# A change to a kernel

A Trainium2 kernel in raw Bass. Each change is traced through the code before it is run; then its result is given, and at the end why.

## The inputs

From the reference program:

~~~python
kernel_name = 'mk_perceiver_d2_seqx_r4_37ab73'
~~~

The reference program's inputs, by name, type and shape:

~~~text
x: float32 [16, 64, 256]
ctx_1024: float32 [16, 1024, 256]
mask_1x1xSxS2_bk0: bool [1, 1, 64, 1024]
L0_xattn_Wq: float32 [256, 256]
L0_xattn_bq: float32 [256]
L0_xattn_Wk: float32 [256, 256]
L0_xattn_bk: float32 [256]
L0_xattn_Wv: float32 [256, 256]
L0_xattn_bv: float32 [256]
L0_xattn_Wo: float32 [256, 256]
L0_xattn_bo: float32 [256]
L0_attn_Wq: float32 [1024, 256]
L0_attn_Wk: float32 [1024, 256]
L0_attn_Wv: float32 [1024, 256]
L0_attn_Wo: float32 [256, 1024]
L0_attn_q_gamma: float32 [64]
L0_attn_q_beta: float32 [64]
L0_attn_k_gamma: float32 [64]
L0_attn_k_beta: float32 [64]
L0_ffn_weights: float32 [256, 256]
L0_ffn_scale: float32 [256]
L0_ffn_bias: float32 [256]
L1_xattn_Wq: float32 [256, 256]
L1_xattn_bq: float32 [256]
L1_xattn_Wk: float32 [256, 256]
L1_xattn_bk: float32 [256]
L1_xattn_Wv: float32 [256, 256]
L1_xattn_bv: float32 [256]
L1_xattn_Wo: float32 [256, 256]
L1_xattn_bo: float32 [256]
L1_attn_ln1_g: float32 [256]
L1_attn_ln1_b: float32 [256]
L1_attn_ln2_g: float32 [256]
L1_attn_ln2_b: float32 [256]
L1_attn_rms_in_w: float32 [256]
L1_attn_Wq: float32 [256, 256]
L1_attn_Wk: float32 [256, 256]
L1_attn_Wv: float32 [256, 512]
L1_attn_conv_q_w: float32 [256, 4]
L1_attn_conv_k_w: float32 [256, 4]
L1_attn_conv_v_w: float32 [512, 4]
L1_attn_Wa: float32 [256, 4]
L1_attn_dt_bias: float32 [4]
L1_attn_A_log: float32 [4]
L1_attn_Wb: float32 [256, 4]
L1_attn_Wg: float32 [256, 512]
L1_attn_o_norm_w: float32 [128]
L1_attn_Wo: float32 [512, 256]
L1_attn_W2: float32 [256, 256]
L1_attn_b2: float32 [256]
L1_ffn_W1: float32 [8, 256, 1024]
L1_ffn_b1: float32 [8, 1024]
L1_ffn_W2: float32 [8, 1024, 256]
L1_ffn_b2: float32 [8, 256]
L1_ffn_Wr: float32 [256, 8]
L1_ffn_br: float32 [8]
~~~

## The kernel

This version passes the check below. Parts that the changes do not touch are left out, as marked.

~~~python
import concourse.bass as bass
from concourse import mybir
from contextlib import ExitStack, contextmanager
import numpy as np
F32 = mybir.dt.float32
BF16 = mybir.dt.bfloat16
U8 = mybir.dt.uint8
U32 = mybir.dt.uint32
ALU = mybir.AluOpType
ACT = mybir.ActivationFunctionType
AXX = mybir.AxisListType.X
P = 128
B, S, D = 16, 64, 256
SK = 1024
N = B * S
NT = N // P
KC = D // P
# ... lines 18 to 25 left out
NU = 2 * NMORE + 2
T_HI, T_GE, T_U, T_NU, NTAB = NBLK, 2 * NBLK, 2 * NBLK + NMORE, 2 * NBLK + NMORE + NU, 2 * NBLK + NMORE + 2 * NU
HA, DA = 16, 64
QKV = HA * DA
HG, KD, VD = 4, 64, 128
# ... lines 31 to 36 stand in the diff
    at = 0
    for name, n in (("a_bq", 2), ("a_bk", 2), ("a_bv", 2), ("b_qg", 1), ("b_qb", 1), ("b_kg", 1), ("b_kb", 1),
                    ("d_bq", 2), ("d_bk", 2), ("d_bv", 2), ("e_g2", 2), ("e_b2", 2),
                    ("e_cw", 32), ("f_b1", 64)):
        COLS[name] = (at, n)
        at += n
    COLS["_"] = (at, 0)
    at = 0
    for name, n in (("a_bo", 256), ("c_scale", 256), ("c_bias", 256), ("d_bo", 256), ("e_g1", 256), ("e_b1", 256),
                    ("e_rms", 256), ("e_w2b", 256), ("e_on", 128), ("e_dt", 4), ("e_alog", 4), ("f_b2", 2048),
# ... lines 47 to 58 left out
        ctx.taken = taken
# ... lines 60 to 62 left out
def stage_semaphore(nc, ctx, name):
    ctx.taken.append(nc.alloc_semaphore(name))
# ... lines 65 to 67 left out
    s.stats, s.mv, s.veps, s.std, s.rstd, s.xn, s.tp, s.xt = (
        sem(f"{tag}_{n}") for n in ("stats", "meanvar", "vareps", "std", "rstd", "normed", "transposed", "xt"))
# ... lines 70 to 102 left out
def xt_scalar(act, s, banks, xt, scale=None, bias=None):
# ... lines 104 to 109 left out
def stage_abc(nc, c):
    with stage_semaphores(nc) as ctx:
        def sb(name, shape, dt=F32):
            return ctx.enter_context(nc.sbuf_tensor("a_" + name, shape, dt))
        def sem(name):
            return stage_semaphore(nc, ctx, "a_" + name)
        def sems(prefix, names):
            return {n: sem(prefix + n) for n in names.split()}
        w = c.w
        xn = sb("xn", [P, NT, D])
        xt = c.dk
# ... lines 121 to 128 left out
        seen = sb("seen", [P, NBLK + 1])
# ... lines 130 to 140 left out
        last = sb("last", [P, 1])
# ... lines 142 to 162 left out
        lsum = sb("lsum", [P, 2, 8])
# ... lines 164 to 169 left out
        t1 = sb("t1", [P, KC, S])
        t2 = sb("t2", [P, KC, S])
        ot = sb("ot", [P, KC, B, S])
# ... lines 173 to 175 left out
        eps = sb("eps", [P, 1])
        lnv = sb("lnv", [P, NT])
        wm = sb("wm", [P, 2, KC * HA])
        cm = sb("causal", [P, S])
        ss = sb("ss", [P, 2, HA])
        lss = sb("lss", [P, 2, HA])
        rss = sb("rss", [P, 2, HA])
# ... lines 183 to 188 left out
        sq = (qflat[:, 2 * QKV:3 * QKV], qflat[:, 3 * QKV:4 * QKV])
# ... lines 190 to 200 left out
        bank = [ctx.enter_context(nc.psum_tensor(f"a_bank{i}", [P, 512], F32)) for i in range(8)]
# ... lines 202 to 216 left out
        NB, NC_, ND = (sems(f"n{s_}_", "stats mv lnv rs xn") for s_ in "bcd")
        W = sems("d_", "zero cleared loads fill out")
# ... lines 219 to 320 left out
                pool.tensor_tensor(c.x[:, t, :], c.x[:, t, :], bo2[:, :], ALU.add).then_inc(z["xbo"], 1)
# ... lines 322 to 332 left out
        def exps(act, j, p, out_sem):
            for k in range(KC):
                i = act.activation(pr[:, p, j, k, :], s_bank[j][:, k * KW:(k + 1) * KW], ACT.Exp,
                                   bias=nms[:, p, j, k:k + 1], accum_out=rsum[:, p, 2 * j + k:2 * j + k + 1])
# ... lines 337 to 344 left out
        def _(act):
# ... lines 346 to 403 left out
            def squares(g, banks, proj, done, t):
                act.wait_ge(proj, t + 1)
                for i in range(2):
                    a = act.activation(sq[g][:, i * 512:(i + 1) * 512], banks[i][:, :], ACT.Square)
                a.then_inc(done, 1)
# ... lines 409 to 419 left out
            def fill_out(i):
                act.wait_ge(W["fill"], i + 1)
                src = q_banks[i % 2][:, :]
                if i < 4:
                    act.activation(c.dk[:, i // 2, (i % 2) * 512:(i % 2 + 1) * 512], src, ACT.Identity,
                                   bias=c.col("d_bk", i // 2)).then_inc(W["out"], 1)
# ... lines 426 to 476 left out
        def _(dve):
            def stats(N_, n0, n1):
# ... lines 479 to 491 left out
            dve.tensor_reduce(seen[:, 0:NBLK], mu8.rearrange("p (r n) -> p r n", n=32), AXX, ALU.max).then_inc(z["seen"], 1)
# ... lines 493 to 495 left out
            dve.tensor_scalar(seen[:, NBLK:NBLK + 1], anyk[:, :], -1.0, 1.0, ALU.mult, ALU.add).then_inc(z["seen"], 1)
            dve.tensor_scalar(bigk[:, :], anyk[:, :], BIG, None, ALU.mult).then_inc(z["seen"], 1)
# ... lines 498 to 588 left out
                dve.scalar_tensor_tensor(t1[:, :, :], o2[:, :, 0, :], eof[:, 0:1], ob, ALU.mult, ALU.add).then_inc(L["t1"], 1)
# ... lines 590 to 598 left out
                    dve.tensor_tensor(lsum[:, b % 2, :], rsum[:, b % 2, :], lacc[:, b, :], ALU.add).then_inc(T["lsum"], 1)
# ... lines 600 to 615 left out
                dve.tensor_tensor(ot[:, :, b, :], t2[:, :, :] if b else oacc[:, 0, :, :], rl, ALU.mult).then_inc(T["ot"], 1)
# ... lines 617 to 622 left out
                dve.tensor_tensor(c.x[:, t, :], c.x[:, t, :], src[:, 0:D], ALU.add).then_inc(T["xout"], 1)
# ... lines 624 to 702 left out
                    dve.tensor_tensor(xs, xs, k_banks[0][:, 0:D], ALU.add).then_inc(U["xout"], 1)
# ... lines 704 to 714 left out
                    dve.tensor_tensor(c.x[:, u, :], c.x[:, u, :], y[:, :], ALU.add).then_inc(C["xout"], 1)
# ... lines 716 to 721 left out
        def _(pe):
# ... lines 723 to 846 left out
            def project(t, dst):
                pe.wait_ge(T["ot"], 2 * t + 2)
                for k in range(KC):
                    m = pe.matmul(dst[:, 0:D], ot[:, k, 2 * t:2 * t + 2, :].rearrange("p b s -> p (b s)"), wo[:, k, :],
                                  start=(k == 0), stop=(k == KC - 1))
                m.then_inc(T["oproj"], 1)
# ... lines 853 to 989 left out
            for t in range(NT + 2):
# ... lines 991 to 1055 left out
                if t > 1:
                    pe.wait_ge(C["binary"], 1)
                    pe.wait_ge(C["xt"], t - 1)
                    if t < NT - 1:
                        pe.wait_ge(U["xt"], t + 2)
                    for kk in range(KC):
                        m = pe.matmul(k_banks[1][:, 0:D], xtc[:, t % 2, kk, :], wt[:, kk, :], start=(kk == 0), stop=(kk == KC - 1))
                    m.then_inc(C["proj"], 1)
def stage_kit(nc, ctx, tag, banks=True):
    def sb(name, shape, dt=F32):
        return ctx.enter_context(nc.sbuf_tensor(f"{tag}_{name}", shape, dt))
    def sem(name):
        return stage_semaphore(nc, ctx, f"{tag}_{name}")
    def sems(names):
        return {n: sem(n) for n in names.split()}
    bank = [ctx.enter_context(nc.psum_tensor(f"{tag}_bank{i}", [P, 512], F32)) for i in range(8)] if banks else None
    return sb, sem, sems, bank
# ... lines 1073 to 1079 stand in the diff
        eps = sb("eps", [P, 3])
        sc4 = sb("sc4", [P, 2])
        bq4 = sb("bq4", [P, KC, 2])
        xt = sb("xt", [P, 2, KC, P])
        qbd = sb("qbd", [P, 2, KC, 2, P])
        ngm = sb("ngm", [P, 2, 8])
        lsum = sb("lsum", [P, 2, 2, 8])
# ... lines 1087 to 1090 left out
        ot = sb("ot", [P, 2, KC, P])
        lv = sb("lv", [P, 2, 2])
        rs = sb("rs", [P, 2, 2])
        h0 = sb("h0", [P, 2, D])
        h = sb("h", [P, 2, D])
        hsq = sb("hsq", [P, D])
        ms = sb("ms", [P, 2])
        lms = sb("lms", [P, 2])
# ... lines 1099 to 1105 stand in the diff
            sp.dma_start(cm[:, :], c.d["causalb"]).then_inc(z["causal"], 16)
            for t, n in ((c.e_wqkv, "e_wqkv"), (c.e_wab, "e_wab"), (c.e_wg, "e_wg"), (c.e_wo, "e_wo"), (c.e_w2, "e_w2")):
                sp.dma_start(t[:, :, :], c.d[n].rearrange("(k p) n -> p k n", p=P)).then_inc(z["weights"], 16)
            for t, n in ((c.e_i2, "i2"), (c.e_i2z, "i2z"), (c.e_half, "half32")):
                sp.dma_start(t[:, :], c.d[n]).then_inc(z["weights"], 16)
            sp.dma_start(c.e_mt[:, :, :], c.d["levels"]).then_inc(z["weights"], 16)
            sp.wait_ge(z["weights"], 144)
        @block.gpsimd
        def _(pool):
            for i, v in enumerate((1e-5, 1e-10, 1e-6)):
                pool.memset(eps[:, i:i + 1], v).then_inc(z["eps"], 1)
# ... lines 1117 to 1121 left out
            for t in range(NT):
                pool.tensor_tensor(c.x[:, t, :], c.x[:, t, :], c.row("d_bo"), ALU.add).then_inc(z["xbo"], 1)
# ... lines 1124 to 1210 left out
        def _(dve):
# ... lines 1212 to 1226 left out
            for t in range(NT + 3):
# ... lines 1228 to 1230 left out
                if t > 2:
                    u = t - 3
                    dve.wait_ge(z["rms"], u + 1)
                    if u > 1:
                        dve.wait_ge(z["htp"], u - 1)
                    dve.scalar_tensor_tensor(h[:, u % 2, :], h0[:, u % 2, :], rms[:, u % 2:u % 2 + 1], c.row("e_rms"),
                                             ALU.mult, ALU.mult).then_inc(z["h"], 1)
                if 1 < t < NT + 2:
                    u = t - 2
                    xs = c.x[:, u, :]
                    dve.wait_ge(z["xbo"], u + 1)
                    dve.wait_ge(z["oproj"], u + 1)
                    dve.tensor_tensor(xs, xs, xp_bank[:, 256:512], ALU.add).then_inc(z["xout"], 1)
                    dve.wait_ge(z["xout"], u + 1)
                    dve.bn_stats(w.st[:, u, :], xs).then_inc(z["stats"], 1)
                    dve.wait_ge(z["stats"], u + 1)
                    dve.bn_aggr(w.mv[:, u, :], w.st[:, u, :]).then_inc(z["mv"], 1)
# ... lines 1248 to 1253 stand in the diff
                if 1 < t < NT + 2:
                    dve.wait_ge(z["g1"], u + 1)
                    dve.wait_ge(z["rs"], u + 1)
                    dve.scalar_tensor_tensor(h0[:, u % 2, :], h0[:, u % 2, :], rs[:, u % 2, 1:2], c.row("e_b1"), ALU.mult,
                                             ALU.add).then_inc(z["h0"], 1)
        @block.tensor
        def _(pe):
# ... lines 1261 to 1264 left out
            def queries(t):
                pe.wait_ge(z["xt"], t + 1)
# ... lines 1267 to 1271 left out
            def scores(t):
# ... lines 1273 to 1279 left out
                for b2 in range(2):
                    for k in range(KC):
                        for j in range(4):
                            at = (2 * k + b2) * S
                            rows = slice(32 * j, 32 * j + 32)
# ... lines 1285 to 1297 left out
            def weigh(t):
                pe.wait_ge(z["pt"], 2 * t + 2)
                for k in range(KC):
                    for e in range(2):
                        for j in range(4):
                            for b2 in range(2):
                                keys = slice(64 * b2, 64 * b2 + 64)
                                f = k * P + 32 * j
                                m = pe.matmul(bank[6 + b2][32 * j:32 * j + 32, k * S:(k + 1) * S], c.dv[keys, t, e, f:f + 32],
                                              pt[keys, j // 2, 2 * (j % 2) + k, e * S:(e + 1) * S], start=(e == 0),
                                              stop=(e == 1), tile_position=(64 * b2, 32 * j), skip_group_check=True)
                                if k == KC - 1 and e == 1 and j == 3:
                                    m.then_inc(z["pv"], 1) if b2 else None
                return m
            def project(t):
                pe.wait_ge(z["ot"], t + 1)
# ... lines 1314 to 1319 stand in the diff
            for t in range(NT + 3):
                if t < NT:
                    scores(t)
                if t + 1 < NT:
                    if t > 2:
                        pe.wait_ge(z["ht"], t - 3)
                    turn_x(t + 1)
                if 1 < t < NT + 2:
                    project(t - 2)
                if 0 < t <= NT:
# ... lines 1330 to 1337 stand in the diff
                    pe.wait_ge(z["qbd"], min(t + 2, NT))
                    if u:
                        pe.wait_ge(z["ht"], u)
                    for k in range(KC):
                        m = pe.transpose(m_bank[:, k * P:(k + 1) * P], h[:, u % 2, k * P:(k + 1) * P], c.ident[:, :])
                    m.then_inc(z["htp"], 1)
                if 0 < t <= NT:
# ... lines 1345 to 1357 stand in the diff
        xn, xl, ht = c.xn, c.xl, c.ht
        h = sb("h", [P, NT, D])
        wqkv, wab, wg, wo, w2 = c.e_wqkv, c.e_wab, c.e_wg, c.e_wo, c.e_w2
# ... lines 1361 to 1371 stand in the diff
        den = sb("den", [P, 2, NT, HG])
# ... lines 1373 to 1378 stand in the diff
        ea = sb("ea", [P, HG])
        eps = sb("eps", [P, 3])
        dt = c.dk[:, :, :].rearrange("p k (a s) -> p (k a) s", s=S)
        dts = sb("dts", [P, NB, S])
        lc = sb("ldiag", [P, NB, 32])
        x_ = sb("xinv", [P, NB, 32])
        xT = sb("xinvT", [P, NB, 32])
        lT, aT = dts, dt
        bv = qkv[:, 0:4, :].rearrange("p a (t h n) -> p (a t) h n", h=HG, n=VD)
        de = gate
        oss = sb("oss", [P, NB])
        osd = sb("osd", [P, NB])
        orr = sb("orr", [P, NB])
        ors = sb("ors", [P, NB])
        x1 = wqkv[:, :, :].rearrange("p k (t n) -> p (k t) n", n=D)
        pairs_of = lambda flat: flat.rearrange("p (a n) -> p a n", n=P)
# ... lines 1395 to 1401 stand in the diff
        def octet(a, g):
            return a[:, 8 * g:8 * g + 8, :].rearrange("p a n -> p (a n)")
# ... lines 1404 to 1409 stand in the diff
            pool.memset(eps[:, 1:2], 64e-6).then_inc(z["eps"], 1)
            pool.wait_ge(z["u"], 1)
            pool.tensor_tensor(u[:, :, :], u[:, :, :], c.row("e_dt").unsqueeze(1).to_broadcast([P, NT, HG]), ALU.add
                               ).then_inc(z["u"], 1)
            pool.wait_ge(z["u"], 2)
            pool.tensor_scalar(re[:, :, :], u[:, :, :], 0.0, None, ALU.max).then_inc(z["re"], 1)
            pool.wait_ge(z["re"], 1)
            pool.tensor_scalar(zz[:, :, :], re[:, :, :], -2.0, None, ALU.mult).then_inc(z["zz"], 1)
            pool.wait_ge(z["zz"], 1)
            pool.tensor_tensor(nabs[:, :, :], zz[:, :, :], u[:, :, :], ALU.add).then_inc(z["nabs"], 1)
            pool.wait_ge(z["eb"], 1)
            pool.tensor_scalar(den[:, 1, :, :], eb[:, :, :], 1.0, None, ALU.add).then_inc(z["den"], 1)
            pool.wait_ge(z["ex"], 1)
            pool.tensor_scalar(den[:, 0, :, :], ex[:, :, :], 2.0, None, ALU.add).then_inc(z["den"], 1)
            pool.wait_ge(z["rden"], 1)
            pool.tensor_tensor(zz[:, :, :], ex[:, :, :], rden[:, 0, :, :], ALU.mult).then_inc(z["zz"], 1)
            pool.wait_ge(z["zz"], 2)
            pool.tensor_tensor(z2[:, :, :], zz[:, :, :], zz[:, :, :], ALU.mult).then_inc(z["z2"], 1)
            pool.wait_ge(z["z2"], 1)
            pool.tensor_scalar(po[:, :, :], z2[:, :, :], 1 / 15, LOG1P[0], ALU.mult, ALU.add).then_inc(z["po"], 1)
            for i, k in enumerate(LOG1P[1:] + [1.0]):
                pool.wait_ge(z["po"], 2 * i + 1)
                pool.tensor_tensor(po[:, :, :], po[:, :, :], z2[:, :, :], ALU.mult).then_inc(z["po"], 1)
                pool.wait_ge(z["po"], 2 * i + 2)
                pool.tensor_scalar(po[:, :, :], po[:, :, :], k, None, ALU.add).then_inc(z["po"], 1)
            pool.wait_ge(z["po"], 2 * len(LOG1P) + 1)
            pool.tensor_tensor(po[:, :, :], po[:, :, :], zz[:, :, :], ALU.mult).then_inc(z["lp"], 1)
            pool.wait_ge(z["lp"], 1)
            pool.tensor_scalar(po[:, :, :], po[:, :, :], 2.0, None, ALU.mult).then_inc(z["lp"], 1)
            pool.wait_ge(z["lp"], 2)
            pool.tensor_tensor(sp[:, :, :], po[:, :, :], re[:, :, :], ALU.add).then_inc(z["sp"], 1)
            pool.wait_ge(z["sp"], 1)
            pool.wait_ge(z["ea"], 1)
            pool.tensor_tensor(sp[:, :, :], sp[:, :, :], ea[:, :].unsqueeze(1).to_broadcast([P, NT, HG]), ALU.mult
                               ).then_inc(z["g"], 1)
            pool.wait_ge(z["rss"], 1)
            pool.tensor_tensor(bk[:, :, :], beta, rk, ALU.mult).then_inc(z["bk"], 1)
            for r in range(2):
                pool.tensor_tensor(irep[:, 16 * r:16 * r + 16, :].rearrange("p (t c) n -> p t c n", c=2),
# ... lines 1449 to 1464 stand in the diff
                for b2 in range(2):
# ... lines 1466 to 1476 stand in the diff
            act.activation(ea[:, :], c.row("e_alog"), ACT.Exp).then_inc(z["ea"], 1)
            act.wait_ge(z["nabs"], 1)
            act.activation(ex[:, :, :], nabs[:, :, :], ACT.Exp).then_inc(z["ex"], 1)
            def tap(i):
                m = MS[i]
                act.wait_ge(z["proj"], i + 1)
                if i > 2:
                    act.wait_ge(z["qkv"], i - 2)
                at = 1024 * (i if i < 4 else 2 + i % 2)
                act.activation(cv[:, i % 3, :, :].rearrange("p b s -> p (b s)"), ps[:, at:at + 1024], ACT.Copy,
                               scale=c.col("e_cw", 4 * m + 3)).then_inc(z["tap"], 1)
            def silu(i):
                act.wait_ge(z["conv"], i + 1)
                act.activation(qkv[:, MS[i], :], cv[:, i % 3, :, :].rearrange("p b s -> p (b s)"), ACT.Silu).then_inc(z["qkv"], 1)
            def squares(i):
                if i > 1:
                    act.wait_ge(z["ss"], 1)
                act.wait_ge(z["qkv"], i + 1)
# ... lines 1495 to 1503 stand in the diff
                act.wait_ge(z["lT"], r + 1)
                for q in range(4):
# ... lines 1506 to 1515 stand in the diff
            silu(1)
            squares(1)
            tap(3)
            act.wait_ge(z["eps"], 2)
# ... lines 1520 to 1563 stand in the diff
            for t in range(NT):
                act.wait_ge(z["ogt"], t + 1)
                act.activation(de[:, t, :, :].rearrange("p h n -> p (h n)"), bank[t], ACT.Copy).then_inc(z["ogs"], 1)
            ln_scalar(act, l2, w)
            xt_scalar(act, l2, bank, ht, c.cols[:, COLS["e_g2"][0]:COLS["e_g2"][0] + 2],
                      c.cols[:, COLS["e_b2"][0]:COLS["e_b2"][0] + 2])
            for t in range(NT):
                act.wait_ge(z["b2"], t + 1)
                act.activation(xn[:, t, :], h[:, t, :], ACT.Gelu).then_inc(z["gel"], 1)
        @block.vector
        def _(dve):
            half = lambda a, r: a[:, 16 * r:16 * r + 16, :].rearrange("p a n -> p (a n)")
            dve.wait_ge(z["den"], 2)
            dve.reciprocal(rden[:, :, :, :], den[:, :, :, :]).then_inc(z["rden"], 1)
            def conv(i):
                m = MS[i]
                at = 1024 * (i if i < 4 else 2 + i % 2)
                src = ps[:, at:at + 1024].rearrange("p (b s) -> p b s", s=S)
                o_ = cv[:, i % 3, :, :]
                dve.wait_ge(z["tap"], i + 1)
                for back in range(1, 4):
                    if back > 1:
                        dve.wait_ge(z["part"], 2 * i + back - 1)
                    a = dve.scalar_tensor_tensor(o_[:, :, back:S], src[:, :, 0:S - back], c.col("e_cw", 4 * m + 3 - back),
                                                 o_[:, :, back:S], ALU.mult, ALU.add)
                    a.then_inc(z["part"] if back < 3 else z["conv"], 1)
            def decays(r):
                dve.wait_ge(z["dabc"], r + 1)
                dve.wait_ge(z["irep"], r + 1)
                dve.tensor_tensor_scan(half(dt, r), ps[:, 0:1024], half(irep, r), 0.0, ALU.mult, ALU.add).then_inc(z["scan"], 1)
                dve.wait_ge(z["scan"], r + 1)
                dve.wait_ge(z["dbbc"], r + 1)
                dve.tensor_tensor(half(dts, r), half(dt, r), ps[:, 1024:2048], ALU.mult).then_inc(z["dts"], 1)
            def weighted(r):
                dve.wait_ge(z["dts"], r + 1)
                dve.wait_ge(z["kk"], r + 1)
                dve.tensor_tensor(half(lT, r), half(dts, r), ps[:, 0:1024], ALU.mult).then_inc(z["lT"], 1)
                dve.wait_ge(z["kq"], r + 1)
                dve.tensor_tensor(half(aT, r), half(dt, r), ps[:, 1024:2048], ALU.mult).then_inc(z["aT"], 1)
            for i in range(4):
                conv(i)
            for r in range(2):
# ... lines 1606 to 1638 stand in the diff
            dve.wait_ge(z["bdz"], 4)
            for r in range(2):
                dve.wait_ge(z["zx"], 4 * (LEVELS - 2) + 2 * r + 2)
# ... lines 1642 to 1655 stand in the diff
            dve.tensor_tensor(oss[:, :], oss[:, :], rq2[:, :, :].rearrange("p t h -> p (t h)"), ALU.mult).then_inc(z["oss2"], 1)
            dve.wait_ge(z["osd"], 1)
            dve.reciprocal(orr[:, :], osd[:, :]).then_inc(z["orr"], 1)
            dve.wait_ge(z["orr"], 1)
            dve.tensor_tensor(ors[:, :], orr[:, :], rq.rearrange("p t h -> p (t h)"), ALU.mult).then_inc(z["ors"], 1)
            dve.wait_ge(z["ors"], 1)
            for t in range(NT):
                dve.tensor_tensor(de[:, t, :, :], bank[t].rearrange("p (h n) -> p h n", n=VD),
                                  ors[:, 4 * t:4 * t + 4].unsqueeze(2).to_broadcast([P, HG, VD]), ALU.mult).then_inc(z["on"], 1)
            for t in range(NT):
                dve.wait_ge(z["on"], t + 1)
                dve.wait_ge(z["gw"], t + 1)
                dve.tensor_tensor(bv[:, t, :, :], de[:, t, :, :], gw[:, t, :, :], ALU.mult).then_inc(z["og"], 1)
            for t in range(NT):
                dve.wait_ge(z["enc"], 2 * (t // 2) + 2)
                dve.tensor_tensor(x1[:, t, :], xl[:, t, :], bank[t // 2][:, (t % 2) * D:(t % 2 + 1) * D],
# ... lines 1672 to 1674 left out
            for t in range(NT):
                dve.wait_ge(z["f2"], t // 2 + 1)
                dve.tensor_tensor(h[:, t, :], bank[4 + t // 2][:, (t % 2) * D:(t % 2 + 1) * D], c.row("e_w2b"),
                                  ALU.add).then_inc(z["b2"], 1)
            for t in range(NT):
                dve.wait_ge(z["gel"], t + 1)
                dve.wait_ge(z["xs"], t + 1)
# ... lines 1682 to 1697 stand in the diff
                for g in range(2):
                    for kk in range(KC):
                        a = pe.matmul(ps[:, at + 512 * g:at + 512 * g + 512], wqkv[:, kk, m * P:(m + 1) * P],
                                      ht[:, kk, 512 * g:512 * g + 512], start=(kk == 0), stop=(kk == KC - 1))
                a.then_inc(z["proj"], 1)
            def lengths(dst, done):
                for cc in range(2):
                    by_tile = sq[:, cc, :].rearrange("p (s j n) -> p j s n", s=2, j=4)
# ... lines 1706 to 1709 left out
            def by_token(dst, n):
                pe.wait_ge(z["lrow"], n)
                for i in range(4):
                    a = pe.transpose(dst[:, i * P:(i + 1) * P], lrow[:, i * P:(i + 1) * P], c.ident[:, :])
                a.then_inc(z["lrt"], 1)
            def spread(val, eye, at, r, done):
                for t in range(NT):
                    for cc in range(2):
                        for b2 in range(2):
                            rows = slice(64 * b2, 64 * b2 + 64)
                            a = pe.matmul(ps[rows, at + S * (2 * t + cc):at + S * (2 * t + cc + 1)],
                                          val[rows, t, 2 * cc + r:2 * cc + r + 1].to_broadcast([S, S]), eye[rows, :],
                                          start=True, stop=True, tile_position=(64 * b2, 64 * b2))
                a.then_inc(done, 1)
            def inner(first, at, r, done):
                for t in range(NT):
                    for b2 in range(2):
                        for cc in range(2):
                            tok = slice(t * P + b2 * S, t * P + b2 * S + S)
                            col = at + S * (2 * t + cc)
                            a = pe.matmul(ps[64 * b2:64 * b2 + 64, col:col + S], qkv[64 * r:64 * r + 64, 2 + cc, tok],
# ... lines 1731 to 1742 stand in the diff
            by_token(bank[3], 1)
            for r in range(2):
                if r == 0:
                    pe.wait_ge(z["dec"], 1)
                else:
                    pe.wait_ge(z["lT"], 1)
                spread(dec, i2z, 0, r, z["dabc"])
                project(4 + 2 * r)
                if r == 0:
                    pe.wait_ge(z["conv"], 2)
                    pe.wait_ge(z["bk"], 1)
                else:
                    pe.wait_ge(z["aT"], 1)
                spread(bk, i2, 1024, r, z["dbbc"])
                if r == 0:
                    project(5)
                pe.wait_ge(z["qkv"], 4)
                pe.wait_ge(z["scan"], r + 1)
                inner(2, 0, r, z["kk"])
# ... lines 1762 to 1783 stand in the diff
                        rows = slice(32 * q, 32 * q + 32)
                        i = pe.matmul(dst[rows, (a % 8) * 32:(a % 8 + 1) * 32], lhs[rows, a, :], rhs[rows, a, :], start=True,
# ... lines 1786 to 1807 stand in the diff
                pe.wait_ge(z["yout"], 4 * (LEVELS - 2) + g + 1)
                pe.wait_ge(z["xt"], 4 * (LEVELS - 2) + g + 1)
# ... lines 1810 to 1826 stand in the diff
                    i.then_inc(done, 1)
            apply(xbd, bv, z["bv"], z["dl"])
            pe.wait_ge(z["abd"], 4)
            apply(abd, de, z["de"], z["o"])
            for t in range(NT):
                pe.wait_ge(z["og"], t + 1)
                for hh in range(HG):
# ... lines 1834 to 1850 left out
def stage_f(nc, c, out):
    with stage_semaphores(nc) as ctx:
        sb, sem, sems, bank = stage_kit(nc, ctx, "f")
# ... lines 1854 to 1857 left out
        xt = sb("xt", [P, KC, N])
# ... lines 1859 to 1861 left out
        before = sb("before", [P, P])
# ... lines 1863 to 1867 left out
        lg, sh, ex, eq, cand, hot, posm, posh = (sb(n, [P, NT, E]) for n in "lg sh ex eq cand hot posm posh".split())
# ... lines 1869 to 1877 left out
        row = sb("row", [P, 1], U32)
# ... lines 1879 to 2083 left out
def build(nc, d, out):
    ctx = ExitStack()
    with ctx:
# ... lines 2087 to 2089 left out
        def sb(name, shape, dt=F32):
            return ctx.enter_context(nc.sbuf_tensor(name, shape, dt))
# ... lines 2092 to 2097 left out
        c.rows = sb("rows", [P, NROWS])
        c.w = Names()
        c.w.st = sb("ln_st", [P, NT, 6])
        c.w.mv = sb("ln_mv", [P, NT, 2])
        c.w.ve = sb("ln_ve", [P, NT])
        c.w.sd = sb("ln_sd", [P, NT])
        c.w.rs = sb("ln_rs", [P, NT])
        c.col = lambda n, i: c.cols[:, COLS[n][0] + i:COLS[n][0] + i + 1]
        c.row = lambda n, i=0, m=None: c.rows[:, ROWS[n][0] + i:ROWS[n][0] + i + (m or ROWS[n][1])]
        with ExitStack() as held_d:
            def sb_d(name, shape, dt=F32):
                return held_d.enter_context(nc.sbuf_tensor(name, shape, dt))
            c.dk = sb_d("d_k", [P, KC, N])
            c.dv = sb_d("d_v", [P, NT, 2, D])
            c.d_wq, c.d_wo = sb_d("d_wq", [P, KC, D]), sb_d("d_wo", [P, KC, D])
            with ExitStack() as held:
# ... lines 2114 to 2123 stand in the diff
            stage_e(nc, c)
        stage_f(nc, c, out)
def kernel(**inputs):
    import numpy as _np
    import concourse.bacc as _bacc
# ... lines 2129 to 2142 left out
    rows = _np.concatenate([a[n].ravel() for n in (
# ... lines 2144 to 2146 left out
    part = _np.arange(P)
# ... lines 2148 to 2195 left out
~~~

## The check

Each version is built for the chip and then run in the instruction-level simulator with its race detector on. The run must end, and the outputs must be finite and agree with the reference within bounds. A version can fail by a data race, a semaphore race, a deadlock, NaN or inf, wrong values, a read of memory that it has not written, or a refusal by the build. The simulator fills memory that was never written with NaN and refuses most reads of bytes that still belong to an earlier tile. The race detector takes semaphore waits and drains, with what follows from them, as order. Queue order serves between TensorE's matmuls and transposes, except in the row-tile case below; on another engine it does not order a compute instruction's write after an earlier compute instruction's read, whatever the distance. It also counts as data races, when nothing orders them, two engines on one PSUM bank and 32-partition quadrant, reads included; two matmuls from different row tiles of one tiling mode into one bank and quadrant; and two Pool instructions in which different Q7 cores both read or both write the same 16 partitions, the cores being counted from each operand's start partition. A wait on an engine's compute instruction covers its earlier compute instructions. Most reads of SBUF or PSUM bytes last written under another tensor's name are refused, padding included.

## Change 1, to the kernel above

~~~diff
--- before.py
+++ after.py
@@ -31,6 +31,7 @@
 E, F = 8, 1024
 BIG = 1.0e9
 MAXT = E - 1 + N // P
+AB = 128
 WX = 2 * D + 2
 COLS, ROWS = {}, {}
 def _layout():
@@ -1073,7 +1074,7 @@
 def stage_d(nc, c):
     with stage_semaphores(nc) as ctx:
         sb, sem, sems, _ = stage_kit(nc, ctx, "d", banks=False)
-        ps = ctx.enter_context(nc.psum_tensor("d_ps", [P, 4096], F32))
+        ps = c.ps
         bank = [ps[:, i * 512:(i + 1) * 512] for i in range(8)]
         w = c.w
         cm = sb("causal", [P, S], BF16)
@@ -1099,7 +1100,7 @@
         rms = sb("rms", [P, 2])
         xp_bank, m_bank = bank[6], bank[5]
         z = sems("causal eps half xtp xt qproj qbd scores0 scores1 neg shifted probs lsum linv normed tp pt pv ot oproj "
-                 "xbo xout stats mv lnv rs g1 h0 hsq lms rms h xl htp ht weights")
+                 "xbo xout stats mv lnv rs g1 h0 hsq lms rms h xl htp ht weights gates gate")
         block = ctx.enter_context(nc.Block())
         @block.sync
         def _(sp):
@@ -1248,6 +1249,9 @@
                     dve.wait_ge(z["mv"], u + 1)
                     dve.scalar_tensor_tensor(h0[:, u % 2, :], xs, w.mv[:, u, 0:1], c.row("e_g1"), ALU.subtract, ALU.mult
                                              ).then_inc(z["g1"], 1)
+                if t > 3:
+                    dve.wait_ge(z["gates"], t - 3)
+                    dve.tensor_copy(c.gate[:, t - 4, :], bank[7]).then_inc(z["gate"], 1)
                 if t < NT:
                     for r in range(2):
                         lengths(t, r)
@@ -1314,6 +1318,14 @@
                 for k in range(KC):
                     m = pe.matmul(xp_bank[:, 256:512], ot[:, t % 2, k, :], c.d_wo[:, k, :], start=(k == 0), stop=(k == KC - 1))
                 m.then_inc(z["oproj"], 1)
+            def gates(u):
+                for kk in range(KC):
+                    m = pe.matmul(bank[7], c.ht[:, kk, u * P:(u + 1) * P], c.e_wg[:, kk, :], start=(kk == 0), stop=(kk == KC - 1))
+                m.then_inc(z["gates"], 1)
+            def decay_inputs(u):
+                for kk in range(KC):
+                    pe.matmul(bank[6][:, AB + 8 * u:AB + 8 * u + 8], c.ht[:, kk, u * P:(u + 1) * P], c.e_wab[:, kk, :],
+                              start=(kk == 0), stop=(kk == KC - 1))
             turn_x(0)
             queries(0)
             pe.wait_ge(z["causal"], 16)
@@ -1330,8 +1342,19 @@
                     turn(t - 1, 0)
                 if t + 1 < NT:
                     queries(t + 1)
+                if t > 3:
+                    if t == 4:
+                        pe.wait_ge(z["weights"], 144)
+                    pe.wait_ge(z["ht"], t - 3)
+                    pe.wait_ge(z["ot"], min(t - 1, NT))
+                    if t > NT:
+                        pe.wait_ge(z["gate"], t - 4)
+                    gates(t - 4)
                 if 0 < t <= NT:
                     turn(t - 1, 1)
+                if t > 3:
+                    pe.wait_ge(z["xout"], min(t - 1, NT))
+                    decay_inputs(t - 4)
                 if t > 2:
                     u = t - 3
                     pe.wait_ge(z["h"], u + 1)
@@ -1345,13 +1368,15 @@
                     if t > 1:
                         pe.wait_ge(z["ot"], t - 1)
                         pe.wait_ge(z["xout"], t - 1)
+                    if t > 3:
+                        pe.wait_ge(z["gate"], t - 3)
                     weigh(t - 1)
 LEVELS = 6
 LOG1P = [1 / 13, 1 / 11, 1 / 9, 1 / 7, 1 / 5, 1 / 3]
 def stage_e(nc, c):
     with stage_semaphores(nc) as ctx:
         sb, sem, sems, _ = stage_kit(nc, ctx, "e", banks=False)
-        ps = ctx.enter_context(nc.psum_tensor("e_ps", [P, 4096], F32))
+        ps = c.ps
         bank = [ps[:, i * 512:(i + 1) * 512] for i in range(8)]
         NB = NT * HG
         w = c.w
@@ -1361,11 +1386,11 @@
         i2, i2z, hm, mt = c.e_i2, c.e_i2z, c.e_half, c.e_mt
         irep = sb("irep", [P, NB, S])
         cv = sb("cv", [P, 3, B, S])
-        lm = cv[:, 0, :, :].rearrange("p b (w s) -> p (b w) s", s=32)
+        lm = sb("lmask", [P, NB, 32])
         y = xn[:, 0:NT // 2, :].rearrange("p t (a s) -> p (t a) s", s=32)
         sq = h[:, :, :].rearrange("p (a b) n -> p a (b n)", a=2)
         qkv = sb("qkv", [P, 8, N])
-        gate = sb("gate", [P, NT, HG, VD])
+        gate = c.gate[:, :, :].rearrange("p t (h n) -> p t h n", n=VD)
         gw = c.dv[:, :, :, :].rearrange("p t e (a n) -> p t (e a) n", n=VD)
         u, re, nabs, ex, zz, z2, po, sp, dec, bk, rq2 = (
             sb(n, [P, NT, HG]) for n in "u re nabs ex zz z2 po sp dec bk rq2".split())
@@ -1373,6 +1398,7 @@
         rden = sb("rden", [P, 2, NT, HG])
         eb = sb("eb", [P, NT, HG])
         lrow = sb("lrow", [P, 512])
+        lsum = sb("lsum", [P, NT, HG])
         lss = sb("lss", [P, 2, NT, HG])
         rss = sb("rss", [P, 2, NT, HG])
         rq, rk, beta = rss[:, 0, :, :], rss[:, 1, :, :], rden[:, 1, :, :]
@@ -1395,7 +1421,7 @@
         abd = (pairs_of(ht[:, :, :].rearrange("p k n -> p (k n)")), pairs_of(irep[:, :, :].rearrange("p a n -> p (a n)")))
         xbd = (pairs_of(h[:, :, :].rearrange("p t n -> p (t n)")), pairs_of(wqkv[:, :, :].rearrange("p k n -> p (k n)")))
         l2 = ln_sems(sem, "l2")
-        z = sems("eps proj tap part conv qkv gproj gate gw ab u eb ea re nabs ex den rden zz z2 po lp sp g dec sq ss ssq lrow lrt lss rss bk rq2 "
+        z = sems("eps proj tap part conv qkv gproj gate gw ab u eb ea re nabs ex den rden zz z2 po lp sp g dec sq ss ssq lrow lrt lsum lss graw rss bk rq2 "
                  "irep lc dabc dbbc kk kq scan dts lT aT lm bdz abd y yout zx x xt0 xt xbd vt bv dl de o osq oss oss2 osd orr ors on "
                  "og ogt ogs enc x1 xs f2 b2 gel xout")
         block = ctx.enter_context(nc.Block())
@@ -1404,6 +1430,9 @@
         def blk(t, hh):
             return (hh % 2) * 16 + t * 2 + hh // 2
         MS = (2, 3, 0, 1, 4, 5, 6, 7)
+        VT = (4, 5, 6, 7, 0, 1, 2, 3)
+        Y = [bank[g][:, 0:256] for g in range(4)]
+        Z = [bank[g][:, 256:512] for g in range(4)]
         @block.gpsimd
         def _(pool):
             pool.memset(eps[:, 0:1], 1e-6).then_inc(z["eps"], 1)
@@ -1449,16 +1478,12 @@
                                    i2[:, :].unsqueeze(1).unsqueeze(1).to_broadcast([P, NT, 2, S]),
                                    rk.rearrange("p t (c r) -> p r t c", r=2)[:, r, :, :].unsqueeze(3).to_broadcast([P, NT, 2, S]),
                                    ALU.mult).then_inc(z["irep"], 1)
-            for t in range(NT):
-                pool.wait_ge(z["gate"], t + 1)
-                pool.tensor_tensor(gw[:, t, :, :], gate[:, t, :, :],
-                                   c.row("e_on").unsqueeze(1).to_broadcast([P, HG, VD]), ALU.mult).then_inc(z["gw"], 1)
-            pool.wait_ge(z["rss"], 2)
-            pool.tensor_tensor(rq2[:, :, :], rq, rq, ALU.mult).then_inc(z["rq2"], 1)
+            pool.wait_ge(z["lc"], 2)
+            pool.tensor_tensor(lm[:, :, :], lc[:, :, :], mt[:, 1:2, :].to_broadcast([P, NB, 32]), ALU.mult).then_inc(z["lm"], 1)
             pool.wait_ge(z["ssq"], 1)
+            pool.wait_ge(z["proj"], 8)
             pool.wait_ge(z["aT"], 2)
-            pool.wait_ge(z["lT"], 2)
-            for a in abd + xbd:
+            for a in xbd + abd:
                 pool.memset(a, 0.0).then_inc(z["bdz"], 1)
             pool.wait_ge(z["bdz"], 4)
             for r in range(2):
@@ -1466,11 +1491,17 @@
                     rows = slice(64 * b2, 64 * b2 + 64)
                     pool.tensor_copy(abd[r][rows, :, rows], aT[rows, 16 * r:16 * r + 16, :]).then_inc(z["abd"], 1)
             for t in range(NT):
+                pool.wait_ge(z["gate"], t + 1)
+                pool.tensor_tensor(gw[:, t, :, :], gate[:, t, :, :],
+                                   c.row("e_on").unsqueeze(1).to_broadcast([P, HG, VD]), ALU.mult).then_inc(z["gw"], 1)
+            pool.wait_ge(z["rss"], 2)
+            pool.tensor_tensor(rq2[:, :, :], rq, rq, ALU.mult).then_inc(z["rq2"], 1)
+            for t in range(NT):
                 pool.wait_ge(z["x1"], t + 1)
                 pool.tensor_tensor(c.x[:, t, :], c.x[:, t, :], x1[:, t, :], ALU.add).then_inc(z["xs"], 1)
         @block.scalar
         def _(act):
-            ab = bank[7][:, 0:64].rearrange("p (t n) -> p t n", n=8)
+            ab = bank[6][:, AB:AB + 64].rearrange("p (t n) -> p t n", n=8)
             act.wait_ge(z["ab"], 1)
             act.activation(u[:, :, :], ab[:, :, 0:4], ACT.Copy).then_inc(z["u"], 1)
             act.activation(eb[:, :, :], ab[:, :, 4:8], ACT.Exp, scale=-1.0).then_inc(z["eb"], 1)
@@ -1495,9 +1526,9 @@
                 act.activation(sq[:, i % 2, :], qkv[:, MS[i], :], ACT.Square).then_inc(z["sq"], 1)
             def rows_out(src):
                 act.activation(lrow[:, :], src, ACT.Copy).then_inc(z["lrow"], 1)
+            by_head = lambda a: a.rearrange("p (c t n) -> p t c n", c=2, n=32)[:, :, :, 0:2]
             def inverse_lengths(g, src):
-                by_head = src.rearrange("p (c t n) -> p t c n", c=2, n=32)[:, :, :, 0:2]
-                act.activation(lss[:, g, :, :].rearrange("p t (c n) -> p t c n", c=2), by_head, ACT.Ln, scale=1.0 if g else 64.0, bias=eps[:, 1 - g:2 - g]).then_inc(z["lss"], 1)
+                act.activation(lss[:, g, :, :].rearrange("p t (c n) -> p t c n", c=2), src, ACT.Ln, scale=1.0 if g else 64.0, bias=eps[:, 1 - g:2 - g]).then_inc(z["lss"], 1)
                 act.wait_ge(z["lss"], 2 - g)
                 act.activation(rss[:, g, :, :], lss[:, g, :, :], ACT.Exp, scale=-0.5).then_inc(z["rss"], 1)
             def diagonal(r):
@@ -1506,10 +1537,19 @@
                     rows, cols = slice(32 * q, 32 * q + 32), slice(32 * (q % 2), 32 * (q % 2) + 32)
                     a = act.activation(lc[rows, 16 * r:16 * r + 16, :], lT[rows, 16 * r:16 * r + 16, cols], ACT.Copy)
                 a.then_inc(z["lc"], 1)
+            def gates_out(t0, t1):
+                for t in range(t0, t1):
+                    act.activation(c.gate[:, t, :], c.gate[:, t, :], ACT.Silu).then_inc(z["gate"], 1)
+            def factors_out(lv):
+                for g in range(4):
+                    act.wait_ge(z["y"], 4 * (lv - 1) + g + 1)
+                    act.activation(octet(y, g), Y[g], ACT.Copy).then_inc(z["yout"], 1)
             tap(0)
             act.wait_ge(z["g"], 1)
             act.activation(dec[:, :, :], sp[:, :, :], ACT.Exp, scale=-1.0).then_inc(z["dec"], 1)
             tap(1)
+            act.wait_ge(z["gproj"], 1)
+            act.activation(c.gate[:, NT - 1, :], bank[7], ACT.Copy).then_inc(z["graw"], 1)
             silu(0)
             squares(0)
             tap(2)
@@ -1520,44 +1560,48 @@
             act.wait_ge(z["ss"], 1)
             rows_out(bank[2])
             act.wait_ge(z["lrt"], 1)
-            inverse_lengths(1, bank[3])
+            inverse_lengths(1, by_head(bank[3]))
             silu(2)
             tap(4)
             silu(3)
+            squares(2)
+            squares(3)
             tap(5)
             silu(4)
+            diagonal(0)
             tap(6)
             silu(5)
-            diagonal(0)
+            diagonal(1)
             tap(7)
-            silu(6)
-            diagonal(1)
-            silu(7)
-            squares(2)
-            squares(3)
-            for t in range(NT):
-                act.wait_ge(z["gproj"], t + 1)
-                act.activation(gate[:, t, :, :].rearrange("p h n -> p (h n)"), bank[t], ACT.Silu).then_inc(z["gate"], 1)
             act.wait_ge(z["ssq"], 1)
             rows_out(bank[0])
             act.wait_ge(z["lrt"], 2)
-            inverse_lengths(0, bank[1])
-            for lv in range(1, LEVELS):
-                for g in range(4):
-                    act.wait_ge(z["y"], 4 * (lv - 1) + g + 1)
-                    act.activation(octet(y, g), bank[g][:, 0:256], ACT.Copy).then_inc(z["yout"], 1)
+            act.activation(lsum[:, :, :].rearrange("p t (c n) -> p t c n", c=2), by_head(bank[1]), ACT.Copy).then_inc(z["lsum"], 1)
+            factors_out(1)
+            silu(6)
+            silu(7)
+            factors_out(2)
+            act.wait_ge(z["graw"], 1)
+            gates_out(0, 3)
+            factors_out(3)
+            gates_out(3, 6)
+            factors_out(4)
+            gates_out(6, NT)
+            factors_out(5)
             act.wait_ge(z["bdz"], 4)
             act.wait_ge(z["xt"], 4 * (LEVELS - 1))
             for r in range(2):
                 for q in range(4):
                     rows = slice(32 * q, 32 * q + 32)
                     act.activation(xbd[r][rows, :, rows], xT[rows, 16 * r:16 * r + 16, :], ACT.Copy).then_inc(z["xbd"], 1)
+            act.wait_ge(z["lsum"], 1)
+            inverse_lengths(0, lsum[:, :, :].rearrange("p t (c n) -> p t c n", c=2))
             act.wait_ge(z["gw"], NT)
-            for t in range(NT):
-                act.wait_ge(z["dl"], t + 1)
+            for i, t in enumerate(VT):
+                act.wait_ge(z["dl"], i + 1)
                 act.activation(de[:, t, :, :].rearrange("p h n -> p (h n)"), bank[t], ACT.Copy).then_inc(z["de"], 1)
-            for t in range(NT):
-                act.wait_ge(z["o"], t + 1)
+            for i, t in enumerate(VT):
+                act.wait_ge(z["o"], i + 1)
                 act.activation(bv[:, t, :, :].rearrange("p h n -> p (h n)"), bank[t], ACT.Square).then_inc(z["osq"], 1)
             act.wait_ge(z["oss2"], 1)
             act.activation(osd[:, :], oss[:, :], ACT.Sqrt, scale=1.0 / VD, bias=eps[:, 0:1]).then_inc(z["osd"], 1)
@@ -1606,33 +1650,31 @@
                 decays(r)
                 conv(4 + r)
                 weighted(r)
-            conv(6)
-            conv(7)
             def mask_level(lv):
                 dve.tensor_tensor(lm[:, :, :], lc[:, :, :], mt[:, lv:lv + 1, :].to_broadcast([P, NB, 32]),
                                   ALU.mult).then_inc(z["lm"], 1)
             def turned(g, n):
                 dve.wait_ge(z["x"], n)
                 dve.transpose(octet(xT, g), octet(x_, g)).then_inc(z["xt"], 1)
-            dve.wait_ge(z["qkv"], 8)
             dve.wait_ge(z["lc"], 2)
-            mask_level(0)
-            dve.wait_ge(z["lm"], 1)
+            dve.tensor_tensor(xT[:, :, :], lc[:, :, :], mt[:, 0:1, :].to_broadcast([P, NB, 32]), ALU.mult).then_inc(z["xt0"], 1)
+            dve.wait_ge(z["xt0"], 1)
             for g in range(4):
                 octo = slice(8 * g, 8 * g + 8)
-                dve.tensor_tensor(xT[:, octo, :], mt[:, 5:6, :].to_broadcast([P, 8, 32]), lm[:, octo, :], ALU.subtract
+                dve.tensor_tensor(xT[:, octo, :], mt[:, 5:6, :].to_broadcast([P, 8, 32]), xT[:, octo, :], ALU.subtract
                                   ).then_inc(z["xt"], 1)
-            dve.wait_ge(z["xt"], 4)
-            mask_level(1)
             for g in range(4):
+                dve.wait_ge(z["xt"], g + 1)
                 dve.transpose(octet(x_, g), octet(xT, g)).then_inc(z["x"], 1)
+            conv(6)
+            conv(7)
             for lv in range(1, LEVELS - 1):
                 if lv < LEVELS - 2:
                     dve.wait_ge(z["y"], 4 * lv)
                     mask_level(lv + 1)
                 for g in range(4):
                     dve.wait_ge(z["zx"], 4 * (lv - 1) + g + 1)
-                    dve.tensor_tensor(octet(x_, g), octet(x_, g), bank[4 + g][:, 0:256], ALU.subtract).then_inc(z["x"], 1)
+                    dve.tensor_tensor(octet(x_, g), octet(x_, g), Z[g], ALU.subtract).then_inc(z["x"], 1)
                     if g:
                         turned(g - 1, 4 * lv + g)
                 turned(3, 4 * lv + 4)
@@ -1642,14 +1684,14 @@
                 for b2 in range(2):
                     rows = slice(64 * b2, 64 * b2 + 32)
                     dve.tensor_scalar(xbd[r][rows, :, 64 * b2 + 32:64 * b2 + 64].rearrange("p (g a) n -> p g a n", g=2),
-                                      ps[rows, 2048 + 1024 * r:3072 + 1024 * r].rearrange("p (g a n) -> p g a n", g=2, n=32)[:, :, 0:8, :],
+                                      ps[rows, 1024 * r:1024 * r + 1024].rearrange("p (g a n) -> p g a n", g=2, n=32)[:, :, 8:16, :],
                                       -1.0, None, ALU.mult).then_inc(z["xbd"], 1)
-            for t in range(NT):
-                dve.wait_ge(z["vt"], t + 1)
+            for i, t in enumerate(VT):
+                dve.wait_ge(z["vt"], i + 1)
                 dve.tensor_tensor(bv[:, t, :, :], bank[t].rearrange("p (h n) -> p h n", n=VD),
                                   beta[:, t, :].unsqueeze(2).to_broadcast([P, HG, VD]), ALU.mult).then_inc(z["bv"], 1)
-            for t in range(NT):
-                dve.wait_ge(z["osq"], t + 1)
+            for i, t in enumerate(VT):
+                dve.wait_ge(z["osq"], i + 1)
                 dve.reduce_sum(oss[:, 4 * t:4 * t + 4], bv[:, t, :, :], AXX).then_inc(z["oss"], 1)
             dve.wait_ge(z["oss"], NT)
             dve.wait_ge(z["rq2"], 1)
@@ -1682,16 +1724,17 @@
                 dve.tensor_tensor(c.x[:, t, :], c.x[:, t, :], xn[:, t, :], ALU.add).then_inc(z["xout"], 1)
         @block.tensor
         def _(pe):
-            for t in range(NT):
-                for kk in range(KC):
-                    i = pe.matmul(bank[7][:, 8 * t:8 * t + 8], ht[:, kk, t * P:(t + 1) * P], wab[:, kk, :],
-                                  start=(kk == 0), stop=(kk == KC - 1))
+            last = NT - 1
+            for kk in range(KC):
+                i = pe.matmul(bank[6][:, AB + 8 * last:AB + 8 * last + 8], ht[:, kk, last * P:N], wab[:, kk, :],
+                              start=(kk == 0), stop=(kk == KC - 1))
             i.then_inc(z["ab"], 1)
             def project(i):
                 m = MS[i]
                 if i == 3:
                     pe.wait_ge(z["u"], 1)
                     pe.wait_ge(z["eb"], 1)
+                    pe.wait_ge(z["graw"], 1)
                 if i > 3:
                     pe.wait_ge(z["conv"], i - 1)
                 at = 1024 * (i if i < 4 else 2 + i % 2)
@@ -1731,12 +1774,13 @@
                                           qkv[64 * r:64 * r + 64, first + cc, tok], start=True, stop=True,
                                           tile_position=(64 * r, 64 * b2))
                 a.then_inc(done, 1)
-            def gates(t):
-                for kk in range(KC):
-                    a = pe.matmul(bank[t], ht[:, kk, t * P:(t + 1) * P], wg[:, kk, :], start=(kk == 0), stop=(kk == KC - 1))
-                a.then_inc(z["gproj"], 1)
-            for i in range(4):
-                project(i)
+            project(0)
+            project(1)
+            for kk in range(KC):
+                i = pe.matmul(bank[7], ht[:, kk, last * P:N], wg[:, kk, :], start=(kk == 0), stop=(kk == KC - 1))
+            i.then_inc(z["gproj"], 1)
+            project(2)
+            project(3)
             pe.wait_ge(z["sq"], 2)
             pe.wait_ge(z["conv"], 2)
             lengths(bank[2], z["ss"])
@@ -1762,22 +1806,12 @@
                 pe.wait_ge(z["dts"], r + 1)
                 inner(0, 1024, r, z["kq"])
             project(7)
-            for t in range(NT):
-                if t == 0:
-                    pe.wait_ge(z["lT"], 2)
-                if t == 2:
-                    pe.wait_ge(z["aT"], 2)
-                if t == 4:
-                    pe.wait_ge(z["conv"], 7)
-                if t == 6:
-                    pe.wait_ge(z["conv"], 8)
-                gates(t)
             pe.wait_ge(z["sq"], 4)
-            pe.wait_ge(z["gate"], 2)
+            pe.wait_ge(z["lT"], 2)
             lengths(bank[0], z["ssq"])
             by_token(bank[1], 2)
-            pe.wait_ge(z["gate"], NT)
-            pe.wait_ge(z["lss"], 2)
+            pe.wait_ge(z["aT"], 2)
+            pe.wait_ge(z["lsum"], 1)
             def product(dst, lhs, rhs, g):
                 for a in range(8 * g, 8 * g + 8):
                     for q in range(4):
@@ -1786,22 +1820,22 @@
                                       stop=True, tile_position=(32 * q, 32 * q))
                 return i
             with pe.Fori(1, LEVELS - 1) as lv:
-                pe.wait_ge(z["lm"], lv + 1)
+                pe.wait_ge(z["lm"], lv)
                 for g in range(4):
                     pe.wait_ge(z["x"], 4 * lv + g - 3)
                     pe.nop(nofuse=True)
-                    product(bank[g], lm, x_, g).then_inc(z["y"], 1)
+                    product(Y[g], lm, x_, g).then_inc(z["y"], 1)
                 for g in range(4):
                     pe.wait_ge(z["yout"], 4 * lv + g - 3)
                     pe.wait_ge(z["xt"], 4 * lv + g - 3)
                     pe.nop(nofuse=True)
-                    product(bank[4 + g], xT, y, g).then_inc(z["zx"], 1)
+                    product(Z[g], xT, y, g).then_inc(z["zx"], 1)
             for g in range(4):
                 pe.wait_ge(z["x"], 4 * (LEVELS - 2) + g + 1)
                 for a in range(8 * g, 8 * g + 8):
                     for b2 in range(2):
                         low, high = slice(64 * b2, 64 * b2 + 32), slice(64 * b2 + 32, 64 * b2 + 64)
-                        i = pe.matmul(bank[g][high, (a % 8) * 32:(a % 8 + 1) * 32], lT[low, a, 32:64], x_[low, a, :], start=True,
+                        i = pe.matmul(Y[g][high, (a % 8) * 32:(a % 8 + 1) * 32], lT[low, a, 32:64], x_[low, a, :], start=True,
                                       stop=True, tile_position=(64 * b2, 64 * b2 + 32))
                 i.then_inc(z["y"], 1)
             for g in range(4):
@@ -1810,17 +1844,19 @@
                 for a in range(8 * g, 8 * g + 8):
                     for b2 in range(2):
                         low, high = slice(64 * b2, 64 * b2 + 32), slice(64 * b2 + 32, 64 * b2 + 64)
-                        i = pe.matmul(bank[4 + g][low, (a % 8) * 32:(a % 8 + 1) * 32], y[high, a, :], xT[high, a, :], start=True,
+                        i = pe.matmul(Z[g][low, (a % 8) * 32:(a % 8 + 1) * 32], y[high, a, :], xT[high, a, :], start=True,
                                       stop=True, tile_position=(64 * b2 + 32, 64 * b2))
                 i.then_inc(z["zx"], 1)
-            pe.wait_ge(z["xbd"], 12)
-            for t in range(NT):
+            pe.wait_ge(z["qkv"], 8)
+            for n, t in enumerate(VT):
+                if n == 4:
+                    pe.wait_ge(z["xbd"], 12)
                 for hh in range(HG):
                     i = pe.transpose(bank[t][:, hh * P:(hh + 1) * P], qkv[:, 4 + hh, t * P:(t + 1) * P], c.ident[:, :])
                 i.then_inc(z["vt"], 1)
             def apply(mats, vec, ready, done):
-                for t in range(NT):
-                    pe.wait_ge(ready, t + 1)
+                for n, t in enumerate(VT):
+                    pe.wait_ge(ready, n + 1)
                     for hh in range(HG):
                         i = pe.matmul(bank[t][:, hh * VD:(hh + 1) * VD], mats[hh % 2][:, 2 * t + hh // 2, :], vec[:, t, hh, :],
                                       start=True, stop=True)
@@ -2114,10 +2150,12 @@
                 c.b_weights = [held.enter_context(nc.sbuf_tensor(f"b_{n}", [P, k, m], F32)) for n, k, m in (
                     ("wq", KC, QKV), ("wk", KC, QKV), ("wv", KC, QKV), ("wo", QKV // P, D))]
                 stage_abc(nc, c)
+            c.ps = held_d.enter_context(nc.psum_tensor("de_ps", [P, 4096], F32))
             c.xl = sb_d("e_xl", [P, NT, D])
             c.ht = sb_d("e_ht", [P, KC, N])
             c.e_wqkv, c.e_wg, c.e_wab = sb_d("e_wqkv", [P, KC, 1024]), sb_d("e_wg", [P, KC, 512]), sb_d("e_wab", [P, KC, 8])
             c.e_wo, c.e_w2 = sb_d("e_wo", [P, HG, D]), sb_d("e_w2", [P, KC, D])
+            c.gate = sb_d("e_gate", [P, NT, HG * VD])
             c.e_i2, c.e_i2z, c.e_half = sb_d("e_i2", [P, S]), sb_d("e_i2z", [P, S]), sb_d("e_half", [P, 32])
             c.e_mt = sb_d("e_mt", [P, LEVELS, 32])
             stage_d(nc, c)
~~~

### Trace

1. Hunks in order.
- `AB = 128`: a column offset into bank 6.
- stage_d: `ps = c.ps`; new sems `gates`, `gate`.
- stage_d DVE: copies `bank[7]` to `c.gate[:, t-4, :]`.
- stage_d PE: new `gates(u)` (bank 7) and `decay_inputs(u)` (bank 6, columns 128+8u), their waits, and a `gate` wait before `weigh`.
- stage_e: `ps = c.ps`; `lm` gets its own tensor; `gate` aliases `c.gate`; new `lsum`, `graw`, `VT`; `Y` and `Z` are the two halves of banks 0-3.
- Pool: level-1 mask added; memsets reordered, `proj` wait added, `lT` wait dropped; `gw` and `rq2` moved later.
- ACT: `ab` read from bank 6; raw copy of gate tile 7; reordered sequence; `VT` order.
- DVE: `xT` built in place; `conv(6)`, `conv(7)` moved; reads of `Z`.
- PE: only tile 7 projected; gates loop removed; `lm` wait is now `lv`; transposes in `VT` order.
- build: `de_ps`, `e_gate` (16 KiB per partition).

2. stage_d, bank 7. `weigh` writes `bank[6 + b2]` columns 0:128, and the `ot` producer reads them. The loop runs t = 0..10, so `gates` covers u = 0..6.
- t=4: `gates(0)` waits `ot >= 3`, so the readers of `weigh(2)` are done. `weigh(3)` waits `gate >= 1`.
- t=8: `weigh(7)` waits `gate >= 5`, the copy of u=4.
- t=9, 10: no `weigh` runs at or after these. `gates(5)` waits `gate >= 5` and `ot >= 8`; `gates(6)` waits `gate >= 6`.
- For t ≤ 8, the previous copy is covered by the `gate` wait before `weigh(t-2)`.

Can the DVE copy block a cycle? At trip t it needs `gates >= t-3`, which PE raises in its own trip t after `ht`, `ot`. The DVE work before the copy needs `project(t-2)`, issued earlier by PE. The producers of `ot` and `ht` are left out.

3. stage_d, bank 6. `decay_inputs` waits `xout >= min(t-1, 8)`, which covers the DVE read of `xp_bank[:, 256:512]` for u = t-2. The earlier `ot` wait covers the columns 0:128 readers. Columns 128..184 lie outside 0:128 and 256:512. According to the Trainium skill, "PSUM — Partial Sum Buffer", a later start matmul clears bits and not data, so finished sums survive. `weigh` writes bank 6 from row tile 0 with 64 rows and `decay_inputs` uses the full array, so the tiling modes differ. The columns used by `turn_x` and the reader of its output are left out. At t=10, `decay_inputs(6)` carries no increment, but the later `htp` transposes do.

4. stage_e start. The `ab` matmul writes columns 184:192. ACT reads 128:192 under the same tensor `de_ps`, so the name check holds. `project(3)` writes banks 6-7 after waiting `u`, `eb`, `graw`. Does `graw` deadlock? It follows `tap(1)`, which needs `proj >= 2`, and `gproj` is issued right after `project(1)`. `project(2)` writes banks 4-5, away from the bank 7 read. No cycle forms.

5. ACT order against PE.
- `squares(2)` overwrites `sq` after `ss >= 1`.
- `tap(4)` needs `project(4)`, `tap(5)` needs `project(5)`, `tap(6)` needs `project(6)` (`conv >= 5`).
- `diagonal(1)` needs `lT >= 2`, from `weighted(1)`, after `conv(5)` and `inner` r=1; none needs later ACT work.
- `tap(7)` needs `project(7)` (`conv >= 6`) and `qkv >= 5`; both precede it.
- `lengths(bank[0])` waits `lT >= 2`, covering the DVE read of banks 0-1. `by_token(bank[1], 2)` follows `lrow >= 2`. The products wait `aT >= 2` (banks 2-3) and `lsum >= 1` (the ACT reads of banks 0 and 1).
- `silu(6)`, `silu(7)` need `conv(6)`, `conv(7)`, which DVE runs before its level loop.

6. Y and Z in one bank. At level lv:
- `product(Y[g])` waits `x >= 4lv+g-3`, the DVE subtract that read `Z[g]` of level lv-1. That subtract followed `zx`, which followed `yout`, so the ACT read of `Y[g]` is covered too.
- `product(Z[g])` waits `yout`, which covers the ACT read.
- ACT's read at the next level follows `y`, hence the DVE read. DVE's read follows `zx`, hence `yout`.

The `lm` count: Pool gives 1, and `mask_level(2..4)` gives 2..4 for lv = 2..4, which matches the wait on `lv`. `mask_level(2)` waits `y >= 4`, ordering it after Pool's write.

7. Row tiles within a bank. `product` uses tile (32q, 32q) into quadrant q. At g=3, Z level lv and Y level lv+1 share row tile q per quadrant and are ordered through `x` in any case. In the last level, `Y[g][high]` comes from row tile 64·b2 into quadrant 2·b2+1, after `x >= 17+g`, which follows `zx` of level 4. `Z[g][low]` comes from row tile 64·b2+32 after `yout`, which follows the Y matmuls. The DVE view `[:, :, 8:16, :]` selects columns 256:512 of banks 2r and 2r+1, which is Z. It waits `zx >= 18+2r`, after the ACT reads.

8. In-place `xT`. The subtract waits `xt0 >= 1`; each transpose waits `xt >= g+1`. `turned` later overwrites `xT[g]` after `x`, which follows `zx`. Both SBUF inputs start at partition 0.

9. Pool memsets. `xbd[0]` is `h`, which holds `sq`, covered by `ssq`. `xbd[1]` is `wqkv` and `abd[0]` is `ht`, both covered by `proj >= 8`. `abd[1]` is `irep`, read by the scan, covered by `aT >= 2`. The dropped `lT` wait guarded nothing further here, and `lc >= 2` implies it. The new `lm` operation has all operands at partition 0 in SBUF.

10. Gates. Tiles 0-6 come from stage_d; tile 7 comes from `graw`, waited before `gates_out`. `gw` aliases `c.dv`, unused in stage_e before. The `de` writes wait `gw >= 8`. Pool reaches `gw` after the `abd` copies and needs `gate`, which ACT raises without needing later Pool work. `rq2` waits `rss >= 2`, raised before ACT's `gw` wait; DVE needs it only after `oss`. `lss >= 2` is the self-wait for g=0.

11. VT transposes. Banks 4-7 are written after `qkv >= 8`, which follows `conv(7)`, the last reader. Banks 0-3 wait `xbd >= 12`. `apply(xbd, ...)` is issued after that wait and waits `bv >= n+1`, covering the DVE read of the same bank. The second `apply` waits `de` in the same order. The `bv` alias `qkv[:, 0:4]` was last read by `inner` and `squares`, ordered through `vt`. `de[:, t]` is rewritten after `ors`, which follows every `o`.

12. Space. stage_d gains 16 KiB; stage_e moves `gate` and gains 4 KiB for `lm` plus 128 bytes. The total cannot be formed from the printed lines. `de_ps` is allocated after stage_abc frees its banks and released before stage_f.

13. No fault follows from the printed lines. The riskiest new access is `decay_inputs` writing bank 6 beside other readers, closed for the printed readers by the `ot` and `xout` waits; the users of `turn_x` output and the SBUF total remain unseen. The forecast is a pass.

Verdict before the run: it passes the check (chance of passing: 62 in 100).

### Result

The version failed with a data race.

~~~text
RaceCondition: Serialization hazard (Pool instruction with Q7 core 0 reading SBUF partitions 64-79 then Pool instruction with Q7 core 4 reading SBUF partitions 64-79): the earlier instruction is Pool instruction #140 and engine Pool is only synchronized with Pool instructions through #136 when the current instruction issues; two Q7 cores both reading, or both writing, the same 16 SBUF partitions at the same time can corrupt data and hang the Pool engine (seen on trn2 hardware). Make the Pool engine wait for the earlier instruction's completion before it issues the current one.
Earlier instruction:
I-6198 :  PL TensorCopy out=[dt.float32@e_irep_set+131136:[[2048, 64], [128, 16], [1, 64]]] in=[dt.float32@d_k_set+132096:[[2048, 64], [1, 1024]]]  update:S[e_abd]++1
Current instruction:
I-6200 :  PL TensorTensor wait:S[e_gate]>=1 out=[dt.float32@d_v_set:[[4096, 128], [1, 512]]] in=[dt.float32@e_gate_set:[[4096, 128], [1, 512]], dt.float32@rows_set+2048:[[4240, 128], [0, 4], [1, 128]]] op=AluOpType.mult  update:S[e_gw]++1
~~~

## Trying a fix

The earlier instruction, #140, is the last `abd` copy, r=1 and b2=1: its input offset 132096 is 64*2048+1024 in `c.dk`. It starts at partition 64, so core 0 serves partitions 64-79. The current instruction is `gw` for t=0; it starts at partition 0, so core 4 serves them. Pool's knowledge ends at #136, the last of the four memsets that `bdz >= 4` covers; the copies are #137-#140. `gate >= 1` comes from ACT and covers no copy. The change set this off by moving the `gw` loop directly behind the copies. A repair must make Pool wait for `abd >= 4`. One wait after both copy loops serves every `gw` tile, `rq2` and the x1 additions; the copies among themselves keep each core on its own partitions.

~~~diff
--- before.py
+++ after.py
@@ -1491,4 +1491,5 @@
                     rows = slice(64 * b2, 64 * b2 + 64)
                     pool.tensor_copy(abd[r][rows, :, rows], aT[rows, 16 * r:16 * r + 16, :]).then_inc(z["abd"], 1)
+            pool.wait_ge(z["abd"], 4)
             for t in range(NT):
                 pool.wait_ge(z["gate"], t + 1)
~~~

Four copies raise `abd` to exactly 4 without needing later work, so the new wait completes and orders #140 before the first `gw`. It adds no increment and no space, and PE's own `abd >= 4` is unchanged. The remaining risk is a later fault that the stopped run hid, in the shared Y/Z banks or the `VT` passes; recounting their printed waits shows none, which favours a pass. Chance of passing: 84 in 100.

The patched version passed the check.

The pass confirms that the wait closes the reported pair and that no other fault stopped this run; the patched version was not run on a chip. The patch cures the fault and keeps the moved loop. "A repair must make Pool wait for `abd >= 4`" is too strong: another order that follows from the fourth copy's completion, such as a drain, would serve. Putting the `gw` loop back before the memsets would separate the reported pair too, but it would undo that move. It would also leave `rq2`, which starts at partition 0 and waits only on `rss`, behind the copies with the same hazard. `rq2` could not move back with the loop, because ACT raises the second `rss` only after its own wait for `bdz >= 4`.

## Why change 1 failed

The check's Pool rule decides this, as the message states it: two Pool instructions whose different Q7 cores both read or both write the same 16 partitions must be ordered, cores being counted from each operand's start partition.

In the passing kernel the `gw` loop ran before `pool.wait_ge(z["bdz"], 4)`, and the instruction after the copies waited on `x1`, downstream of `pe.wait_ge(z["abd"], 4)`. The message says that the harm was seen on trn2 hardware.

The trace in hindsight. Step 10 stood on the pair and tested it only for deadlock: "Pool reaches `gw` after the `abd` copies and needs `gate`, which ACT raises without needing later Pool work." The copies and `gw` share no tensor, and the step looked for no order between them. Step 9 applied the start-partition test to the `lm` operation alone ("all operands at partition 0") and never to the copies.

The diff printed the evidence as context: `rows = slice(64 * b2, 64 * b2 + 64)` gives the b2=1 copies a start at partition 64, and the 128-partition `gw` loop now follows them with only a `gate` wait. The check's description states the core rule. Step 13's "No fault follows from the printed lines" is false. Step 10 does hold on the point it tested: `gate` needs no later Pool work.

To carry over. When a change adds or moves a Pool instruction or drops a wait, compare the operands' start partitions of the Pool instructions that now stand before and after one another, even where they share no tensor. Where two reads, or two writes, put different cores on the same 16 partitions, look for a wait or a drain that orders the later instruction after the earlier one's completion.
